# A change to a kernel

A Trainium2 kernel in Tile for eight cores. Each change is traced through the code before it is run; then its result is given, and at the end why.

## The inputs

From the reference program:

~~~python
kernel_name = 'mk_seq_preln_d1_jaxref_r4_e4cb5b'
~~~

The reference program's inputs, by name, type and shape, before any split over the cores:

~~~text
L0_attn_x: bfloat16 [8, 1024, 256]
L0_attn_ln1_g: bfloat16 [256]
L0_attn_ln1_b: bfloat16 [256]
L0_attn_ln2_g: bfloat16 [256]
L0_attn_ln2_b: bfloat16 [256]
L0_attn_Wr: bfloat16 [256, 256]
L0_attn_Ww: bfloat16 [256, 256]
L0_attn_Wk: bfloat16 [256, 256]
L0_attn_Wv: bfloat16 [256, 256]
L0_attn_Wo: bfloat16 [256, 256]
L0_attn_time_decay: bfloat16 [256]
L0_attn_time_first: bfloat16 [256]
L0_attn_Wkey: bfloat16 [1024, 256]
L0_attn_Wval: bfloat16 [256, 1024]
L0_attn_Wrec: bfloat16 [256, 256]
L0_ffn_expert_sel: bfloat16 [32, 256]
L0_ffn_keys: bfloat16 [32, 256, 128]
L0_ffn_values: bfloat16 [32, 128, 256]
~~~

## The kernel

This version passes the check below.

~~~python
import math
from contextlib import ExitStack
import concourse.bass as bass
import concourse.tile as tile
from concourse import mybir
from concourse.masks import make_identity
AF = mybir.ActivationFunctionType
ALU = mybir.AluOpType
BF = mybir.dt.bfloat16
F32 = mybir.dt.float32
S, D, F, NE, P = 1024, 256, 1024, 32, 128
EPS = 1e-5
LN_SCALE = 2.0 ** -37
WKV_EPS = 1e-8
TMAX = 256
TILES = [1, 2, 2, 2, 1]
STARTS = [0, 1, 3, 5, 7]
NCH = len(TILES)
LEAD = 2
MOE = "abcdefgh"[:NCH]
NWARM = 160
ORDER = (
    "0000000000XX0010000000XX01111WW1110WWW0000WWWWWWWWWW01111010000100100000011WW11W00022210022111W11000"
    "0002112002W22W002000W00W11W1111000WWWWW2211111113022WWWWW2000W00021111W12220001021121112200000003111"
    "1000003130114112210011001100002211211122200131111000000a111112a33a2311233a22aaa221111a333a33a2a1112a"
    "222222a11311113333a111aa222231a11333333a2aa22224aaa23aa33aa333122bbb4b2222b33333bb44b222bbbb22223223"
    "33332222233344bbb3333bbb222222bb34bbbb222bbbb222bba44222244bb22bbbb244222444bbb332bbb22bbbbb44444444"
    "bbbbbbbbbbbb4444bbc33c33344bc4c44333ccc4434444333ccc3333444433cccccc333cc333333334cccccc4c4333ccc333"
    "3ccc3333cb3ccc334443344cccccc444c34344444444cccc3444ccccccccccc444ccc4dd444dc4444dd444dddddc44dddddd"
    "ddddddddd444ddddddddddddddddddddddddddddd44cddddddeedeeeedeeeeeeeeeeeeeeeeeeeedeeeeeee"
)
CHOICE = (
    "xWr=A xWv=A n100=V tx00=V tx01=V db0=P db1=V mn0=V rw0=V n200=P oo0=P ty00=A "
    "ty01=A kx00=A kk00=P kx02=A kk02=P kx04=A kk04=P kx06=A kk06=V mr0=P oa0=V yc0=A "
    "gc0=V gc4=A gc8=A gc12=A gc16=V gc20=A gc24=A gc28=A n110=A n111=P tx10=V tx11=V "
    "mn1=V rw1=V n210=A n211=P oo1=P ty10=A ty11=A kx10=A kk10=P kx12=A kk12=V kx14=A "
    "kk14=P kx16=A kk16=P mr1=V oa1=V n310=A n311=P yc1=A sg1=P sm1_2=P sm1_4=V sm1_8=P "
    "sm1_10=P sm1_14=V sm1_16=V sm1_20=P sm1_22=V sm1_26=V sm1_28=V n120=P n121=P tx20=A tx21=A mn2=V "
    "rw2=P n220=P n221=P oo2=P ty20=A ty21=A kx20=A kk20=A kx22=A kk22=P kx24=A kk24=P "
    "kx26=A kk26=A mr2=V oa2=V n320=V n321=A yc2=V sg2=V sm2_2=P sm2_4=V sm2_8=P sm2_10=V "
    "sm2_14=V sm2_16=V sm2_20=V sm2_22=P sm2_26=V sm2_28=V n130=A n131=P tx30=A tx31=A mn3=V rw3=V "
    "n230=V n231=A oo3=P ty30=A ty31=A kx30=A kk30=P kx32=A kk32=V kx34=A kk34=P kx36=A "
    "kk36=A mr3=V oa3=V n330=P n331=V yc3=V sg3=P sm3_2=V sm3_4=V sm3_8=V sm3_10=V sm3_14=V "
    "sm3_16=V sm3_20=V sm3_22=V sm3_26=V sm3_28=V n140=A tx40=A tx41=A mn4=V rw4=P n240=V oo4=V "
    "ty40=A ty41=A kx40=A kk40=A kx42=A kk42=V kx44=A kk44=A kx46=V kk46=V mr4=V oa4=P "
    "n340=A yc4=A sg4=V sm4_4=V sm4_8=V sm4_16=V sm4_20=V sm4_28=V "
)
def input_shard_spec():
    return {"L0_attn_x": (("core_a", "core_b", "hbm"), None, None)}
def kernel(tc, ins, outs):
    nc = tc.nc
    out = outs[0]
    x = ins["L0_attn_x"]
    PSUM = bass.MemoryType.PSUM
    with ExitStack() as es:
        def pool(name, bufs, **kw):
            return es.enter_context(tc.tile_pool(name=name, bufs=bufs, **kw))
        const = pool("const", 1)
        work = pool("work", 1)
        small = pool("small", 6)
        scp = pool("scp", 4)
        krp = pool("krp", 4)
        gbp = pool("gbp", 8)
        dram = pool("dram", 1, space=bass.MemoryType.DRAM)
        psAs = [pool(f"psA{i}", n, space=PSUM) for i, n in enumerate((2, 2, 1))]
        psS = pool("psS", 2, space=PSUM)
        psO = pool("psO", 1, space=PSUM)
        nc.scalar.preload_act_table_set("natural_log_exp_and_others")
        ident = const.tile([P, P], BF, name="ident")
        make_identity(nc, ident[:])
        xt = [const.tile([P, TILES[c], D], BF, name=f"x{c}") for c in range(NCH)]
        def loadx(eng, c):
            eng.dma_start(out=xt[c][:], in_=x[0, STARTS[c] * P:(STARTS[c] + TILES[c]) * P, :].rearrange("(n p) d -> p n d", p=P))
        NV = 5
        colb = const.tile([P, NV, 2], BF, name="colb")
        colf = const.tile([P, NV, 2], F32, name="colf")
        def loadcol(eng, i, key):
            eng.dma_start(out=colb[:, i, :], in_=ins[key][:].rearrange("(h p) -> p h", p=P))
        def cvt(i, n):
            return nc.gpsimd.tensor_copy(colf[:, i:i + n, :], colb[:, i:i + n, :])
        g1, b1, tdec, g2, b2 = (colf[:, i, :] for i in range(NV))
        def loadT(name, key, rows, cols):
            t = const.tile([P, cols // P, rows], BF, name=name)
            nc.sync.dma_start_transpose(out=t[:], in_=ins[key][:, :])
            return t
        loadx(nc.sync, 0)
        loadcol(nc.scalar, 0, "L0_attn_ln1_g")
        loadcol(nc.scalar, 1, "L0_attn_ln1_b")
        WwT = loadT("WwT", "L0_attn_Ww", D, D)
        WkT = loadT("WkT", "L0_attn_Wk", D, D)
        plain = {}
        for w in ("Wr", "Wv"):
            plain[w] = work.tile([P, 2, D], BF, name={"Wr": "ew2", "Wv": "den2"}[w])
            (nc.scalar if w == "Wr" else nc.sync).dma_start(out=plain[w][:], in_=ins[f"L0_attn_{w}"][:, :].rearrange("(a p) d -> p a d", p=P))
        loadx(nc.sync, 1)
        loadcol(nc.sync, 2, "L0_attn_time_decay")
        loadcol(nc.sync, 3, "L0_attn_ln2_g")
        loadcol(nc.sync, 4, "L0_attn_ln2_b")
        WrT = const.tile([P, 2, D], BF, name="WrT")
        WvT = const.tile([P, 2, D], BF, name="WvT")
        WoT = loadT("WoT", "L0_attn_Wo", D, D)
        WkeyT = loadT("WkeyT", "L0_attn_Wkey", F, D)
        WrecT = loadT("WrecT", "L0_attn_Wrec", D, D)
        loadx(nc.sync, 2)
        WvalT = loadT("WvalT", "L0_attn_Wval", D, F)
        selT = loadT("selT", "L0_ffn_expert_sel", NE, D)
        for c in range(3, NCH):
            loadx(nc.sync, c)
        keys = const.tile([P, 2, NE, P], BF, name="keys")
        vals = const.tile([P, NE, D], BF, name="vals")
        for q in range(4):
            e0 = q * 8
            for h in range(2):
                nc.sync.dma_start(out=keys[:, h, e0:e0 + 8, :],
                                  in_=ins["L0_ffn_keys"][e0:e0 + 8, h * P:(h + 1) * P, :].rearrange("e p f -> p e f"))
            nc.sync.dma_start(out=vals[:, e0:e0 + 8, :],
                              in_=ins["L0_ffn_values"][e0:e0 + 8].rearrange("e f v -> f e v"))
        def cst(name, v):
            t = const.tile([P, 1], F32, name=name)
            nc.vector.memset(t[:], v)
            return t
        c_eps = cst("c_eps", EPS)
        c_eps2 = cst("c_eps2", EPS * EPS)
        dbc = const.tile([P, 2, TMAX], F32, name="dbc")
        decay = const.tile([P, 2], F32, name="decay")
        nc.gpsimd.memset(dbc[:], 1.0)
        def stats(src, tag, out):
            n = src.shape[1]
            mv = small.tile([P, n, 2], F32, name=f"mv{tag}")
            out.append(mv)
            sts = [small.tile([P, 6], F32, name=f"st{tag}{i}") for i in range(n)]
            for i in range(n):
                yield nc.vector.bn_stats(sts[i][:], src[:, i, :])
            for i in range(n):
                yield nc.vector.bn_aggr(mv[:, i, :], sts[i][:])
        def rstd(mv, bias, scale, tag, out):
            r = small.tile([P, mv.shape[1]], F32, name=f"r{tag}")
            out.append(r)
            yield nc.scalar.activation(r[:], mv[:, :, 1], AF.Ln, bias=bias[:], scale=scale)
            yield nc.scalar.activation(r[:], r[:], AF.Exp, scale=-0.5)
        last = {}
        engines = {"V": nc.vector, "P": nc.gpsimd, "A": nc.scalar}
        choice = dict(w.split("=") for w in CHOICE.split())
        def pick(key, default):
            return engines[choice.get(key, default)]
        def affine(eng, dst, src, scale, bias):
            if eng is nc.scalar:
                return eng.activation(dst, src, AF.Identity, bias=bias, scale=scale)
            return eng.tensor_scalar(dst, src, scale, bias, op0=ALU.mult, op1=ALU.add)
        def square(key, dst, src):
            eng = pick(key, "V")
            if eng is nc.scalar:
                return eng.activation(dst, src, AF.Square)
            return eng.tensor_tensor(dst, src, src, op=ALU.mult)
        def relu(key, dst, src):
            eng = pick(key, "A")
            if eng is nc.scalar:
                return eng.activation(dst, src, AF.Relu)
            return eng.tensor_scalar(dst, src, 0.0, None, op0=ALU.max)
        def copy(eng, dst, src):
            return eng.copy(dst, src) if eng is nc.scalar else eng.tensor_copy(dst, src)
        out1s, gbs, yTs, nms = {}, {}, {}, {}
        def normalize(key, dst, src, mv, r):
            n = src.shape[1]
            ks = [f"{key}{i}" for i in range(n)]
            nm = small.tile([P, n], F32, name="nm" + key[:2])
            if all(choice.get(k, "V") == "V" for k in ks):
                yield "C"
            else:
                yield negmr(nm, mv, r)
            for i, k in enumerate(ks):
                eng = pick(k, "V")
                if eng is nc.vector:
                    yield eng.tensor_scalar(dst[:, i, :], src[:, i, :], mv[:, i, 0:1], r[:, i:i + 1],
                                            op0=ALU.subtract, op1=ALU.mult), k
                else:
                    yield affine(eng, dst[:, i, :], src[:, i, :], r[:, i:i + 1], nm[:, i:i + 1]), k
        def negmr(nm, mv, r):
            return nc.vector.scalar_tensor_tensor(nm[:], mv[:, :, 0], -1.0, r, op0=ALU.mult, op1=ALU.mult)
        def one_plus_exp_neg(key, dst, ps, top):
            yield nc.scalar.activation(dst[:], ps[:], AF.Exp, scale=-1.0)
            yield pick(key, "V").tensor_scalar(dst[:], dst[:], top, 1.0, op0=ALU.min, op1=ALU.add), key
        def transpose_to(psA, key, dst, src, g=None, b=None):
            n = src.shape[1]
            ps = psA.tile([P, 2, n * P], BF, name="pa")
            for h in range(2):
                for i in range(n):
                    t = nc.tensor.transpose(ps[:, h, i * P:(i + 1) * P], src[:, i, h * P:(h + 1) * P], ident[:])
                yield t
            if g is None:
                yield copy(pick(key, "A"), dst[:], ps[:]), key
            else:
                for h in range(2):
                    k = f"{key}{h}"
                    yield affine(pick(k, "A"), dst[:, h, :], ps[:, h, :], g[:, h:h + 1], b[:, h:h + 1]), k
        def attn(c):
            NT = TILES[c]
            T = NT * P
            psA = psAs[c % 3]
            z = str(c % 3)
            xc = xt[c]
            res = []
            def wt(name, dt, shape=(P, 2, T)):
                return work.tile(list(shape), dt, name=name + z)
            yield from stats(xc, "1", res)
            mv = res[-1]
            if c == 0:
                yield from rstd(mv, c_eps2, 1.0 + EPS, "r1", res)
                r1 = res[-1]
            else:
                rj = small.tile([P, 2, NT], F32, name="rj")
                yield nc.gpsimd.tensor_scalar(rj[:, 0, :], mv[:, :, 1], 1.0 + EPS, EPS * EPS, op0=ALU.mult, op1=ALU.add)
                yield nc.gpsimd.tensor_scalar(rj[:, 1, :], mv[:, :, 1], EPS, None, op0=ALU.add)
                yield nc.scalar.activation(rj[:], rj[:], AF.Ln)
                yield nc.scalar.activation(rj[:], rj[:], AF.Exp, scale=-0.5)
                r1 = rj[:, 0, :]
                r0 = rj[:, 1, :]
            xn = wt("xn", BF, (P, NT, D))
            yield from normalize(f"n1{c}", xn, xc, mv, r1)
            xnT = wt("xnT", BF)
            if c == 0:
                yield cvt(0, 2)
            yield from transpose_to(psA, f"tx{c}", xnT, xn, g1, b1)
            if c == 0:
                yield nc.scalar.activation(decay[:], colb[:, 2, :], AF.Exp)
                for h in range(2):
                    yield pick(f"db{h}", "P").tensor_scalar(dbc[:, h, :], dbc[:, h, :], decay[:, h:h + 1], None, op0=ALU.mult), f"db{h}"
                yield cvt(3, 2)
            def proj(W):
                ps = psA.tile([P, 2, T], F32, name="pa")
                for h in range(2):
                    for k in range(2):
                        t = nc.tensor.matmul(ps[:, h, :], lhsT=W[:, k, h * P:(h + 1) * P], rhs=xnT[:, k, :],
                                             start=(k == 0), stop=(k == 1))
                return ps, t
            ew = wt("ew", F32)
            psw, t = proj(WwT)
            yield t
            yield nc.scalar.activation(ew[:], psw[:], AF.Exp)
            psk, t = proj(WkT)
            yield t
            yield nc.vector.tensor_tensor(ew[:], psk[:], ew[:], op=ALU.subtract)
            yield nc.scalar.activation(ew[:], ew[:], AF.Exp)
            ek = ew
            den = wt("den", F32)
            num = wt("num", BF)
            last[c] = [(den[:, h, T - 1:T], num[:, h, T - 1:T]) for h in range(2)]
            for h in range(2):
                yield nc.vector.tensor_tensor_scan(den[:, h, :], dbc[:, h, :T], ek[:, h, :], last[c - 1][h][0] if c else 0.0,
                                                   op0=ALU.mult, op1=ALU.add)
            psv, t = proj(WvT)
            yield t
            ev = wt("ev", F32)
            yield nc.vector.scalar_tensor_tensor(ev[:], psv[:], LN_SCALE, ek[:], op0=ALU.mult, op1=ALU.mult)
            psr, t = proj(WrT)
            yield t
            er = wt("er", F32)
            yield from one_plus_exp_neg(f"mn{c}", er, psr, 2.0 ** 40)
            yield nc.vector.scalar_tensor_tensor(er[:], den[:], WKV_EPS, er[:], op0=ALU.add, op1=ALU.mult)
            yield nc.scalar.activation(er[:], er[:], AF.Ln, scale=LN_SCALE)
            for h in range(2):
                yield nc.vector.tensor_tensor_scan(num[:, h, :], dbc[:, h, :T], ev[:, h, :], last[c - 1][h][1] if c else 0.0,
                                                   op0=ALU.mult, op1=ALU.add)
            lb = wt("lb", BF)
            yield nc.scalar.activation(lb[:], er[:], AF.Exp, scale=-1.0)
            rw = wt("rw", BF)
            yield pick(f"rw{c}", "V").tensor_tensor(rw[:], lb[:], num[:], op=ALU.mult), f"rw{c}"
            if c == 0:
                yield from rstd(mv, c_eps, 1.0, "r0", res)
                r0 = res[-1]
            nms[c] = const.tile([P, NT], F32, name=f"nm0_{c}")
            hh = wt("hh", F32, (P, NT, D))
            ps = psA.tile([P, NT, D], F32, name="pa")
            for i in range(NT):
                for k in range(2):
                    t = nc.tensor.matmul(ps[:, i, :], lhsT=rw[:, k, i * P:(i + 1) * P], rhs=WoT[:, k, :],
                                         start=(k == 0), stop=(k == 1))
            yield t
            for i in range(NT):
                yield nc.vector.scalar_tensor_tensor(hh[:, i, :], xc[:, i, :], r0[:, i:i + 1], ps[:, i, :],
                                                     op0=ALU.mult, op1=ALU.add)
            x2 = hh
            yield from stats(x2, "2", res)
            mv2 = res[-1]
            yield from rstd(mv2, c_eps, 1.0, "r2", res)
            r2 = res[-1]
            xn2 = wt("xn", BF, (P, NT, D))
            yield from normalize(f"n2{c}", xn2, x2, mv2, r2)
            yield negmr(nms[c], mv, r0)
            out1 = const.tile([P, NT, D], F32, name=f"out1_{c}")
            yield pick(f"oo{c}", "P").tensor_tensor(out1[:], x2[:], xc[:], op=ALU.add), f"oo{c}"
            x2T = wt("xnT", BF)
            yield from transpose_to(psA, f"ty{c}", x2T, xn2, g2, b2)
            kk = work.tile([P, 8, T], BF, name="kk" + z)
            FG = 2
            for f in range(0, 8, FG):
                ps = psA.tile([P, FG, T], F32, name="pa")
                for j in range(FG):
                    for k in range(2):
                        t = nc.tensor.matmul(ps[:, j, :], lhsT=WkeyT[:, k, (f + j) * P:(f + j + 1) * P], rhs=x2T[:, k, :],
                                             start=(k == 0), stop=(k == 1))
                yield t
                kr = krp.tile([P, FG, T], BF, name="kr" + z)
                yield relu(f"kx{c}{f}", kr[:], ps[:]), f"kx{c}{f}"
                yield square(f"kk{c}{f}", kk[:, f:f + FG, :], kr[:]), f"kk{c}{f}"
            ps = psA.tile([P, NT, D], F32, name="pa")
            for i in range(NT):
                for k in range(2):
                    t = nc.tensor.matmul(ps[:, i, :], lhsT=x2T[:, k, i * P:(i + 1) * P], rhs=WrecT[:, k, :],
                                         start=(k == 0), stop=(k == 1))
            yield t
            rr = wt("ev", F32, (P, NT, D))
            yield from one_plus_exp_neg(f"mr{c}", rr, ps, 2.0 ** 60)
            yield nc.scalar.activation(rr[:], rr[:], AF.Ln)
            yield nc.scalar.activation(rr[:], rr[:], AF.Exp, scale=-1.0)
            pv = psA.tile([P, NT, D], F32, name="pa")
            for i in range(NT):
                for k in range(8):
                    t = nc.tensor.matmul(pv[:, i, :], lhsT=kk[:, k, i * P:(i + 1) * P], rhs=WvalT[:, k, :],
                                         start=(k == 0), stop=(k == 7))
                    if k == 3:
                        yield t
                yield t
            yield nc.vector.tensor_tensor(rr[:], pv[:], rr[:], op=ALU.mult)
            yield pick(f"oa{c}", "V").tensor_tensor(out1[:], rr[:], out1[:], op=ALU.add), f"oa{c}"
            yield from stats(out1, "3", res)
            mv3 = res[-1]
            y = wt("xn", BF, (P, NT, D))
            if c == 0:
                yield nc.vector.tensor_scalar(y[:, 0, :], out1[:, 0, :], mv3[:, 0, 0:1], None, op0=ALU.subtract)
                lv = small.tile([P, 1], F32, name="lv")
                yield nc.scalar.activation(lv[:], mv3[:, :, 1], AF.Ln, bias=c_eps[:])
                nr = small.tile([P, 1], F32, name="nr")
                yield nc.scalar.activation(nr[:], lv[:], AF.Exp, scale=-0.5)
                sd = small.tile([P, 1], F32, name="sd")
                yield nc.scalar.activation(sd[:], lv[:], AF.Exp, scale=0.5)
                yield nc.gpsimd.tensor_scalar(nr[:], nr[:], -1.0, None, op0=ALU.mult)
            else:
                yield from rstd(mv3, c_eps, 1.0, "r3", res)
                r3 = res[-1]
                yield from normalize(f"n3{c}", y, out1, mv3, r3)
            yT = const.tile([P, 2, T], BF, name=f"yT{c}")
            yield from transpose_to(psA, f"yc{c}", yT, y)
            pl = psA.tile([P, NT, NE], F32, name="pa")
            for i in range(NT):
                for k in range(2):
                    t = nc.tensor.matmul(pl[:, i, :], lhsT=yT[:, k, i * P:(i + 1) * P], rhs=selT[:, k, :],
                                         start=(k == 0), stop=(k == 1))
            yield t
            sg = small.tile([P, NT, NE], F32, name="sg")
            yield nc.scalar.activation(sg[:], pl[:], AF.Exp, scale=-1.0 if c else nr[:])
            m8 = small.tile([P, NT, 8], F32, name="m8")
            gt = small.tile([P, NT, NE], BF, name="gt")
            gb = []
            if c == 0:
                yield nc.vector.tensor_scalar(sg[:], sg[:], 1.0, sd[:], op0=ALU.add, op1=ALU.mult)
                yield nc.vector.max(m8[:, 0, :], pl[:, 0, :])
                yield nc.vector.reciprocal(sg[:], sg[:])
            else:
                yield pick(f"sg{c}", "V").tensor_scalar(sg[:], sg[:], 2.0 ** 60, 1.0, op0=ALU.min, op1=ALU.add), f"sg{c}"
                for i in range(NT):
                    yield nc.vector.max(m8[:, i, :], pl[:, i, :])
                yield nc.scalar.activation(sg[:], sg[:], AF.Ln)
                yield nc.scalar.activation(sg[:], sg[:], AF.Exp, scale=-1.0)
            for i in range(NT):
                yield nc.vector.scalar_tensor_tensor(gt[:, i, :], pl[:, i, :], m8[:, i, 3:4], sg[:, i, :],
                                                     op0=ALU.is_ge, op1=ALU.mult)
            out1s[c], gbs[c], yTs[c] = out1, gb, yT
            if c == 0:
                g = const.tile([P, NE, T], BF, name="gb0")
                for q in range(0, NE, 4):
                    pg = psA.tile([P, 4, T], F32, name="pa")
                    for j in range(4):
                        t = nc.tensor.matmul(pg[:, j, :], lhsT=gt[:, 0, q + j:q + j + 1].to_broadcast([P, P]),
                                             rhs=ident[:], start=True, stop=True)
                    yield t
                    gb.append(g[:, q:q + 4, :])
                    yield copy(pick(f"gc{q}", "A"), g[:, q:q + 4, :], pg[:]), f"gc{q}"
            else:
                pg = psA.tile([NE, T], BF, name="pa")
                for i in range(NT):
                    t = nc.tensor.transpose(pg[:, i * P:(i + 1) * P], gt[:, i, :], ident[:])
                yield t
                gT = small.tile([NE, T], BF, name="gT")
                yield nc.vector.tensor_copy(gT[:], pg[:])
                gd = dram.tile([NE, T], BF, name=f"gd{c}")
                yield nc.sync.dma_start(out=gd[:], in_=gT[:])
                for q in range(4):
                    g = gbp.tile([P, 8, T], BF, name="gb")
                    for j in range(0, 8, 512 // T):
                        gb.append(g[:, j:j + 512 // T, :])
                    yield nc.sync.dma_start(out=g[:], in_=gd[q * 8:(q + 1) * 8, :].partition_broadcast(P))
        def moe(c):
            n = TILES[c]
            W = n * P
            G = 512 // W
            yT, gb, out1, nm = yTs[c], gbs[c], out1s[c], nms[c]
            acc = psO.tile([P, n, D], F32, name="acc")
            pend = []
            def keymm(e0):
                ps = psS.tile([P, G, W], F32, name="ps")
                for j in range(G):
                    for k in range(2):
                        t = nc.tensor.matmul(ps[:, j, :], lhsT=keys[:, k, e0 + j, :], rhs=yT[:, k, :],
                                             start=(k == 0), stop=(k == 1))
                yield t
                gsl = gb[e0 // G]
                sc = scp.tile([P, G, W], BF, name="sc")
                if c > 0 and (e0 // G) % 3 != 0:
                    sr = scp.tile([P, G, W], BF, name="sr")
                    yield nc.scalar.activation(sr[:], ps[:], AF.Relu)
                    yield pick(f"sm{c}_{e0}", "V").tensor_tensor(sc[:], sr[:], gsl, op=ALU.mult), f"sm{c}_{e0}"
                else:
                    yield nc.vector.scalar_tensor_tensor(sc[:], ps[:], 0.0, gsl, op0=ALU.max, op1=ALU.mult)
                pend.append((e0, sc))
            def accmm(e0, sc):
                for j in range(G):
                    e = e0 + j
                    for i in range(n):
                        t = nc.tensor.matmul(acc[:, i, :], lhsT=sc[:, j, i * P:(i + 1) * P], rhs=vals[:, e, :],
                                             start=(e == 0 and i == 0), stop=(e == NE - 1), skip_group_check=True)
                return t
            for e0 in range(0, NE, G):
                yield from keymm(e0)
                if len(pend) > LEAD:
                    yield accmm(*pend.pop(0))
            o = const.tile([P, n, D], BF, name=f"o{c}")
            every = const.tile([P, 8, n, D], BF, name=f"every{n}")
            with tc.collective(replica_groups=[list(range(8))], shared_outs=[every[:]], sems=1) as cc:
                (recv,) = cc.sems
                yield "C"
                while pend:
                    yield accmm(*pend.pop(0))
                for i in range(n):
                    yield nc.vector.scalar_tensor_tensor(o[:, i, :], acc[:, i, :], nm[:, i:i + 1], out1[:, i, :],
                                                         op0=ALU.add, op1=ALU.add)
                inc = cc.remote_dma_broadcast_einops(every[:], o[:], remote_sem=recv, repeat="R p n d -> S p R n d")
                cc.wait_inc(recv, inc, acquire=[every[:]])
            yield "C"
            r0 = STARTS[c] * P
            for i in range(n):
                for r in range(0, 8, 4):
                    eng = nc.scalar if c == NCH - 1 and r else nc.sync
                    t = eng.dma_start(out=out[r:r + 4, r0 + i * P:r0 + (i + 1) * P, :].rearrange("r p d -> p r d"),
                                      in_=every[:, r:r + 4, i, :])
            yield t
        def weights():
            for w, dst in (("Wr", WrT), ("Wv", WvT)):
                ps = psS.tile([P, 2, D], BF, name="ps")
                for k in range(2):
                    for a in range(2):
                        t = nc.tensor.transpose(ps[:, k, a * P:(a + 1) * P], plain[w][:, a, k * P:(k + 1) * P], ident[:])
                yield t
                yield copy(pick("x" + w, "V"), dst[:], ps[:]), "x" + w
        def warm():
            wps = psO.tile([P, P], F32, name="acc")
            for _ in range(NWARM):
                yield nc.tensor.matmul(wps[:], lhsT=ident[:], rhs=ident[:], start=True, stop=True)
        streams = {}
        def step(z):
            if z not in streams:
                streams[z] = warm() if z == "W" else weights() if z == "X" else moe(MOE.index(z)) if z in MOE else attn(int(z))
            return next(streams[z], None)
        E = mybir.EngineType
        cnt = {}
        with tc.manual_schedule(engines={E.PE, E.Activation, E.DVE, E.Pool, E.SP}):
            for z in ORDER:
                t = step(z)
                cnt[z] = cnt.get(z, -1) + 1
                tag = t[1] if isinstance(t, tuple) else "-"; t = t[0] if isinstance(t, tuple) else t; lastn = lastn if t is not None and type(t) is str else t.ins.name; print("OPMAP", z, cnt[z], lastn, tag, flush=True)
        for z in "X" + "".join(map(str, range(NCH))) + MOE:
            assert step(z) is None
~~~

## The check

Each version is built for the chip and then run in the instruction-level simulator with its race detector on. The run must end, and the outputs must be finite and agree with the reference within bounds. A version can fail by a data race, a semaphore race, a deadlock, NaN or inf, wrong values, a read of memory that it has not written, or a refusal by the build. The simulator fills memory that was never written with NaN and refuses most reads of bytes that still belong to an earlier tile. Tile gives a tile its slot at its first write; tiles of one tag take their slots in the order in which the code first writes them, while other ready work may be reordered; a deadlock over slots is found when the kernel is built.

## Change 1, to the kernel above

~~~diff
--- before.py
+++ after.py
@@ -4,6 +4,9 @@
 import concourse.tile as tile
 from concourse import mybir
 from concourse.masks import make_identity
+from concourse.libnrt import PhysicalAddress as PA
+from concourse.kernels.custom_comms.operand import get_peer_info
+PAS = {}
 AF = mybir.ActivationFunctionType
 ALU = mybir.AluOpType
 BF = mybir.dt.bfloat16
@@ -49,6 +52,7 @@
     return {"L0_attn_x": (("core_a", "core_b", "hbm"), None, None)}
 def kernel(tc, ins, outs):
     nc = tc.nc
+    E = mybir.EngineType
     out = outs[0]
     x = ins["L0_attn_x"]
     PSUM = bass.MemoryType.PSUM
@@ -434,16 +438,34 @@
                 for i in range(n):
                     yield nc.vector.scalar_tensor_tensor(o[:, i, :], acc[:, i, :], nm[:, i:i + 1], out1[:, i, :],
                                                          op0=ALU.add, op1=ALU.add)
-                inc = cc.remote_dma_broadcast_einops(every[:], o[:], remote_sem=recv, repeat="R p n d -> S p R n d")
-                cc.wait_inc(recv, inc, acquire=[every[:]])
+                if c < NCH - 1:
+                    inc = cc.remote_dma_broadcast_einops(every[:], o[:], remote_sem=recv, repeat="R p n d -> S p R n d")
+                    cc.wait_inc(recv, inc, acquire=[every[:]])
+                else:
+                    for arm in tc.SwitchCoreId(engines=[E.Pool, E.SP, E.Activation], n=128):
+                        rank = arm.logical % 8
+                        base = arm.logical - rank
+                        pas = {PA.from_phys(k).to_logical(): PA.from_phys(k) for k in range(128)} if not PAS else PAS
+                        PAS.update(pas)
+                        peer = get_peer_info(arm.pa, PAS[base])
+                        cc.remote_dma(every[:, rank], o[:], remote_sem=recv, pid=peer.peer_pid, routing_id=peer.peer_routing_id,
+                                      dma_engine_mask=peer.peer_dma_mask)
+                        inc = 0
+                        if rank == 0:
+                            inc = sum(bin(get_peer_info(PAS[base + q], arm.pa).peer_dma_mask).count("1") for q in range(8))
+                            cc.wait_inc(recv, inc, acquire=[every[:]])
+                            store(c, n, every)
             yield "C"
+            if c < NCH - 1:
+                store(c, n, every)
+            yield "C"
+        def store(c, n, every):
             r0 = STARTS[c] * P
             for i in range(n):
                 for r in range(0, 8, 4):
                     eng = nc.scalar if c == NCH - 1 and r else nc.sync
-                    t = eng.dma_start(out=out[r:r + 4, r0 + i * P:r0 + (i + 1) * P, :].rearrange("r p d -> p r d"),
-                                      in_=every[:, r:r + 4, i, :])
-            yield t
+                    eng.dma_start(out=out[r:r + 4, r0 + i * P:r0 + (i + 1) * P, :].rearrange("r p d -> p r d"),
+                                  in_=every[:, r:r + 4, i, :])
         def weights():
             for w, dst in (("Wr", WrT), ("Wv", WvT)):
                 ps = psS.tile([P, 2, D], BF, name="ps")
@@ -461,12 +483,8 @@
             if z not in streams:
                 streams[z] = warm() if z == "W" else weights() if z == "X" else moe(MOE.index(z)) if z in MOE else attn(int(z))
             return next(streams[z], None)
-        E = mybir.EngineType
-        cnt = {}
         with tc.manual_schedule(engines={E.PE, E.Activation, E.DVE, E.Pool, E.SP}):
             for z in ORDER:
-                t = step(z)
-                cnt[z] = cnt.get(z, -1) + 1
-                tag = t[1] if isinstance(t, tuple) else "-"; t = t[0] if isinstance(t, tuple) else t; lastn = lastn if t is not None and type(t) is str else t.ins.name; print("OPMAP", z, cnt[z], lastn, tag, flush=True)
+                step(z)
         for z in "X" + "".join(map(str, range(NCH))) + MOE:
             assert step(z) is None
~~~

### Trace

1. The diff, hunk by hunk.
- Imports add `PA`, `get_peer_info` and a module dictionary `PAS`.
- `E = mybir.EngineType` moves to the top of `kernel`.
- The tail of `moe`: for `c < NCH - 1` the broadcast and wait stay. For `c == 4`, a `SwitchCoreId` over Pool, SP and Activation sends `o[:]` to one peer with `cc.remote_dma`. Only the arm with `rank == 0` runs `cc.wait_inc` and `store`. It touches `every1`, `o4`, the semaphore `recv` and `out`.
- The stores move into a function `store(c, n, every)`.
- The driver loop loses `cnt`, `tag`, `lastn` and the print.

2. Names. Is `E` bound before `E.Pool` is evaluated in `moe`? It is bound at the first lines of `kernel`, and the generator body runs later from `step`. `store` is a nested function of `kernel` defined after `moe` but before the loop over `ORDER`, so the closure is filled by the time of the call. `store` uses `STARTS`, `P`, `NCH`, `nc` and `out`, all visible. `PAS` is read and updated, never rebound, so it stays the module's dictionary. On the first arm `not PAS` is true and 128 keys are made; later arms take `pas = PAS`, and `PAS.update(PAS)` changes nothing.

3. Yield counts, because `ORDER` is a fixed string. The old `moe` yielded "C" after the `with`, issued the stores, and yielded `t`. The new one yields "C", stores if `c < 4`, and yields "C". That is still two yields, so each letter of `ORDER` advances the same pieces. For `c == 4` the stores are now built one step earlier, inside the `with`. The final `assert step(z) is None` gets an exhausted generator as before. The driver no longer reads `t.ins`, so a yielded string does no harm.

4. Shapes of the send. With `c = 4`, `n = 1`: `every` is `[128, 8, 1, 256]` bf16, and `every[:, rank]` is `[128, 1, 256]`. `o` is `[128, 1, 256]`. They match. By rank: core 0 writes slot 0 of core `base`, core 3 writes slot 3 there, core 7 slot 7. Eight disjoint slots fill rank 0's `every1`. On ranks 1 to 7 nothing at all writes `every1` for this chunk.

5. Could the eight writes on rank 0 overtake the store of chunk 0, which shares the tag? The tile name is `f"every{n}"`, so chunks 0 and 4 share one slot of the `bufs=1` pool. Chunk 0's reads are the DMAs on SP issued by `store(0, 1, every)`. Chunk 4 opens `tc.collective(replica_groups=[list(range(8))], shared_outs=[every[:]], sems=1)`, and this is the same opening that announces the buffer to all eight cores; the replica group still contains rank 0. The diff does not alter it. How the ready signals are formed is in code that is not printed, so this rests on the unchanged opening, which names `every[:]` as the shared destination.

6. Semaphore arithmetic. Each of the eight senders names `remote_sem=recv` on the peer `PAS[base]`. The wait on rank 0 is for the sum over `q = 0..7` of the bit counts of `get_peer_info(PAS[base + q], arm.pa).peer_dma_mask`. In an arm with rank 0, `arm.pa` is core `base`, and the sender in arm `base + q` calls `get_peer_info(arm.pa, PAS[base])` with the same pair in the same order. So each term counts the mask that sender used. The Trainium skill, on the DMA engines, says each participating engine posts its own strongly ordered increment after its data; one count per mask bit is consistent with that. The wait asks for the complete sum, so no subset of senders can satisfy it. On ranks 1 to 7 `recv` gets no increment and nobody waits on it, so no hang arises there.

7. Does `store` on rank 0 read `every` before the data lands? `cc.wait_inc(recv, inc, acquire=[every[:]])` precedes `store(c, n, every)` in the same arm, and `acquire` names the full tile. The stores run on `nc.sync` for `r = 0` and `nc.scalar` for `r = 4`; both engines are in the switch's list. That order closes on the acquire.

8. Is `o4` complete when it is sent? `scalar_tensor_tensor(o[:, i, :], acc[:, i, :], nm[:, i:i + 1], out1[:, i, :], ...)` writes it on VectorE before the switch, and `o[:]` is a tracked operand of `cc.remote_dma`. VectorE is outside the switch, so its instructions stay common to all cores. The PSUM operand `acc` is the only PSUM input there, and that line is unchanged.

9. Now `out`, the question being which core writes rows 896 to 1023. Before, every core ran, for `c = 4`, `r0 = 7 * 128 = 896`, two DMAs: `out[0:4, 896:1024, :]` on SP and `out[4:8, 896:1024, :]` on Activation. After the change those two DMAs exist only under `if rank == 0:`. The other call, `if c < NCH - 1: store(c, n, every)`, is false for `c = 4`. No other line in the kernel writes `out`: the remaining stores cover rows 0–127 (`c = 0`), 128–383, 384–639 and 640–895.

10. Does rank 0's store reach the other cores' `out`? `out = outs[0]` is the core's own output argument, and the DMA is an ordinary `dma_start` with no peer. In the earlier chunks, all eight cores each store all eight batch rows, after a broadcast that gives every core the full `every`. That is the pattern of an output replicated on every core: `input_shard_spec` shards only `L0_attn_x`, and nothing declares the output sharded or belonging to one core. One shared buffer written by eight unordered cores would fit less well. Taking the output as replicated, cores 1 to 7 finish with `out[:, 896:1024, :]` never written: 8 × 128 × 256 elements on each of seven cores.

11. What those bytes hold. Memory never written is filled with NaN, so the gap shows as NaN in the outputs of cores 1 to 7 rather than finite wrong numbers. On rank 0 all of `out` is written. Whether the comparison reads every core's copy or only the first is not in the printed lines; if it reads only rank 0, the gap is invisible.

12. Remaining places. For rank 0 sending to itself, `get_peer_info(PAS[base], PAS[base])` is asked for a self route, and the summed count uses the same call, so the two sides agree. Whether the builder accepts a `cc.wait_inc` in only some arms is not printed. The added SBUF use is nil.

13. Weighing. Names, yields, shapes and the receive count hold up. The fault that the printed lines do show is the missing last-chunk store on seven cores, certain on every schedule. It is met when the outputs are examined, and it appears as NaN. The chance of a pass lies in a comparison of rank 0's copy alone. The forecast is a failure by non-finite output.

Verdict before the run: it produces NaN or inf (chance of passing: 40 in 100).

### Result

The version passed the check.

## Why change 1 passed

A near version read memory that it had not written, or went out of bounds:

~~~text
concourse.bass_interp.WorkerFailure: Worker process crashed during simulation: 2 (exit code 1), 3 (exit code 1), 4 (exit code 1), 6 (exit code 1), 7 (exit code 1), 8 (exit code 1)
Worker 2 raised RuntimeError: Attempt to read data for sbuf tensor every1_2174 (id: 354) accessed memory that's potentially conflicting with
- every1_972 (line 431, id: 164)
(The other workers' errors are in this exception's `raised`, and on stderr.)
~~~

From that version to this one:

~~~diff
--- before.py
+++ after.py
@@ -53,4 +53,5 @@
 def kernel(tc, ins, outs):
     nc = tc.nc
+    E = mybir.EngineType
     out = outs[0]
     x = ins["L0_attn_x"]
@@ -442,5 +443,5 @@
                     cc.wait_inc(recv, inc, acquire=[every[:]])
                 else:
-                    for arm in tc.SwitchCoreId(engines=[mybir.EngineType.Pool], n=128):
+                    for arm in tc.SwitchCoreId(engines=[E.Pool, E.SP, E.Activation], n=128):
                         rank = arm.logical % 8
                         base = arm.logical - rank
@@ -454,12 +455,16 @@
                             inc = sum(bin(get_peer_info(PAS[base + q], arm.pa).peer_dma_mask).count("1") for q in range(8))
                             cc.wait_inc(recv, inc, acquire=[every[:]])
+                            store(c, n, every)
             yield "C"
+            if c < NCH - 1:
+                store(c, n, every)
+            yield "C"
+        def store(c, n, every):
             r0 = STARTS[c] * P
             for i in range(n):
                 for r in range(0, 8, 4):
                     eng = nc.scalar if c == NCH - 1 and r else nc.sync
-                    t = eng.dma_start(out=out[r:r + 4, r0 + i * P:r0 + (i + 1) * P, :].rearrange("r p d -> p r d"),
-                                      in_=every[:, r:r + 4, i, :])
-            yield t
+                    eng.dma_start(out=out[r:r + 4, r0 + i * P:r0 + (i + 1) * P, :].rearrange("r p d -> p r d"),
+                                  in_=every[:, r:r + 4, i, :])
         def weights():
             for w, dst in (("Wr", WrT), ("Wv", WvT)):
@@ -479,5 +484,4 @@
                 streams[z] = warm() if z == "W" else weights() if z == "X" else moe(MOE.index(z)) if z in MOE else attn(int(z))
             return next(streams[z], None)
-        E = mybir.EngineType
         with tc.manual_schedule(engines={E.PE, E.Activation, E.DVE, E.Pool, E.SP}):
             for z in ORDER:
~~~

For chunk 4 only rank 0 receives. Every core pushes `o[:]` into `every[:, rank]` of core `PAS[base]`, so on ranks 1 to 7 nobody writes this `every1`, which shares its one slot with chunk 0's tile. The easiest break is a store that reads it there.

The near version did that. Its store stood after the switch, so all cores ran it. The message blames a read of `every1_2174` over bytes still counted to `every1_972`. The name `every1` is made only for `n = 1`, so these are the tiles of chunks 4 and 0. Six workers are listed; if workers are numbered from one, rank 0's is not among them, but the numbering is not printed, nor why a seventh is missing.

Here `store(c, n, every)` stands under `if rank == 0:`, after `cc.wait_inc(recv, inc, acquire=[every[:]])`, and `if c < NCH - 1:` bars the common call. The rule is the message's and the check's: most reads of bytes that still belong to an earlier tile are refused. `cc.wait_inc` holds no engine by itself; rank 0's later reads of the buffer named in `acquire` wait for that arm's count, and `inc` sums the masks the eight senders used. `engines=[E.Pool, E.SP, E.Activation]` brings in the queues that the stores use.

Ranks 1 to 7 leave `out[:, 896:1024, :]` unstored. The check evidently does not reject that; which copies it compares is not printed. No chip run is shown.

The trace in hindsight. Steps 10 and 13 went wrong in their conclusion. Step 9 correctly found the two DMAs only under `if rank == 0:`. Step 10 then took `out` as a copy that every core must fill, step 11 turned the gap into NaN in the outputs of cores 1 to 7, and step 13 turned that into NaN in the compared result. Which copies are compared was assumed; step 11 itself said the printed lines do not tell, yet step 13 called the fault certain on every schedule. The pass shows that the gap is not counted against the version.

The printed code shows intent: every arm sends to `PAS[base]`, so only rank 0 holds chunk 4's whole result, and `if c < NCH - 1:` deliberately keeps the others from storing. That did not prove what the check compares, but it called for a lower weight. Step 4 saw that ranks 1 to 7 get no data, and step 5 the shared slot; no step joined them to see that the `rank == 0` guard averts the stale read. Step 7 and the receive count of step 6 hold. Step 6's reason for the absence of a hang on ranks 1 to 7 does not: every announced count is waited for at the end of the kernel, and it is the join of the switch that pads `recv` on those cores up to rank 0's total.

To carry over. When a broadcast becomes a send to one core, check that every read of the receive buffer sits in that core's arm, after its acquire, and that the switch lists the reading engines. Do not call another core's unwritten output a certain failure without knowing which copies are compared.
